# A change to a kernel

A Trainium2 kernel in raw Bass. Each change is traced through the code before it is run; then its result is given, and at the end why.

## The inputs

From the reference program:

~~~python
kernel_name = 'mk_seq_postln_d1_jaxref_r8_72d564'
_drawn_inputs = setup_inputs
def setup_inputs(seed: int=0):
    np.random.seed(seed)
    _w = jnp.asarray
    def _L0_attn_setup():
        import jax, jax.numpy as jnp
        import numpy as np
        EMBED_DIM = 256
        NUM_HEADS = 16
        HEAD_DIM = EMBED_DIM // NUM_HEADS
        BASE = 10000.0
        def rotate_half(x):
            half = x.shape[-1] // 2
            x1, x2 = (x[..., :half], x[..., half:])
            return jnp.concatenate([-x2, x1], axis=-1)
        def apply_rope(x, base=BASE):
            S, Dh = (x.shape[-2], x.shape[-1])
            inv_freq = 1.0 / base ** (jnp.arange(0, Dh, 2, dtype=jnp.float32) / Dh)
            t = jnp.arange(S, dtype=jnp.float32)
            freqs = jnp.einsum('i,j->ij', t, inv_freq)
            emb = jnp.concatenate([freqs, freqs], axis=-1)
            return x * jnp.cos(emb) + rotate_half(x) * jnp.sin(emb)
        key = jax.random.key(seed)
        ks = jax.random.split(key, 9)
        B, S, D = (2, 256, EMBED_DIM)
        xavier = lambda k, shape: jax.random.uniform(k, shape, jnp.float32, -1.0, 1.0) * float(np.sqrt(6.0 / (shape[0] + shape[1])))
        return {'x': jax.random.normal(ks[0], (B, S, D), jnp.float32), 'q_w': xavier(ks[1], (D, D)), 'k_w': xavier(ks[2], (D, D)), 'v_w': xavier(ks[3], (D, D)), 'q_b': jnp.zeros((D,), jnp.float32), 'k_b': jnp.zeros((D,), jnp.float32), 'v_b': jnp.zeros((D,), jnp.float32), 'out_w': xavier(ks[4], (D, D)), 'out_b': jnp.zeros((D,), jnp.float32)}
    _L0_attn_in = _L0_attn_setup()
    def _L0_ffn_setup():
        import jax, jax.numpy as jnp
        import numpy as np
        B, S, H, E, I, TOPK = (1, 128, 256, 16, 128, 2)
        SCALE = 1.0
        key = jax.random.key(seed)
        k0, k1, k2, k3 = jax.random.split(key, 4)
        hidden_states = jax.random.normal(k0, (B, S, H), dtype=jnp.float32)
        gate_w = jax.random.normal(k1, (E, H), dtype=jnp.float32) * 0.02
        gate_up_proj = jax.random.normal(k2, (E, H, 2 * I), dtype=jnp.float32) / np.sqrt(H)
        down_proj = jax.random.normal(k3, (E, I, H), dtype=jnp.float32) / np.sqrt(I)
        return {'hidden_states': hidden_states, 'gate_w': gate_w, 'gate_up_proj': gate_up_proj, 'down_proj': down_proj}
    _L0_ffn_in = _L0_ffn_setup()
    _d = {'L0_attn_x': _L0_attn_in['x'], 'L0_attn_q_w': _L0_attn_in['q_w'], 'L0_attn_k_w': _L0_attn_in['k_w'], 'L0_attn_v_w': _L0_attn_in['v_w'], 'L0_attn_q_b': _L0_attn_in['q_b'], 'L0_attn_k_b': _L0_attn_in['k_b'], 'L0_attn_v_b': _L0_attn_in['v_b'], 'L0_attn_out_w': _L0_attn_in['out_w'], 'L0_attn_out_b': _L0_attn_in['out_b'], 'L0_ffn_gate_w': _L0_ffn_in['gate_w'], 'L0_ffn_gate_up_proj': _L0_ffn_in['gate_up_proj'], 'L0_ffn_down_proj': _L0_ffn_in['down_proj']}
    _x0 = _d['L0_attn_x']
    _d['L0_attn_x'] = jax.random.normal(jax.random.fold_in(jax.random.key(seed), 1), (16, 256, 256), dtype=_x0.dtype)
    del _x0
    return _d
def setup_inputs(seed=0):
    import zlib
    import numpy as np
    out = dict(_drawn_inputs(seed))
    spreads = {'L0_attn_q_b': (0.0, 0.1),
     'L0_attn_k_b': (0.0, 0.1),
     'L0_attn_v_b': (0.0, 0.1),
     'L0_attn_out_b': (0.0, 0.1)}
    factors = {}
    for name, (base, spread) in spreads.items():
        noise = np.random.default_rng([zlib.crc32(name.encode()), seed]).standard_normal(out[name].shape)
        drawn = base * np.exp(spread * noise) if base else spread * noise
        out[name] = jnp.asarray(drawn.astype(out[name].dtype))
    for name, factor in factors.items():
        out[name] = (out[name] * factor).astype(out[name].dtype)
    return out
~~~

## The kernel

This version passes the check below. Parts that the changes do not touch are left out, as marked.

~~~python
from contextlib import ExitStack
import concourse.bass as bass
import numpy as np
from concourse import mybir
ALU = mybir.AluOpType
ACT = mybir.ActivationFunctionType
AX = mybir.AxisListType
F32 = mybir.dt.float32
BF16 = mybir.dt.bfloat16
F16 = mybir.dt.float16
I32 = mybir.dt.int32
U32 = mybir.dt.uint32
P = 128
B, S, D = 16, 256, 256
H, DH = 16, 16
E, I, TOPK = 16, 128, 2
TOK = B * S
TILES = TOK // P
KC = D // P
ST = S // P
EPS = 1e-5
SCALE = float(DH) ** -0.5
NBLK = (TOK * TOPK + E * (P - 1)) // P
NBLK += NBLK % 2
CAP = TOK + P
DEAD = NBLK - TOK * TOPK // P
SLOTS = E * CAP + DEAD * P
ROW = D + 2
GT = 4
GROUPS = TILES // GT
WARM_UP = 8
QROWS = 6 * DH
SROWS = QROWS + 2
CONST = {}
# ... lines 35 to 39 left out
NCONST = _at
ROTATION = 3 * S
UNITS = [
# ... lines 43 to 51 left out
NAMES = [u[1] for u in UNITS]
LAG = {u[1]: u[2] for u in UNITS}
BANK = {name: n % 2 for n, name in enumerate(NAMES)}
MAXLAG = 6
ITERATIONS = B + MAXLAG
ROUTE_STEPS = 6
TABLE_STEPS, TURN_STEPS, WEIGHT_STEPS = 13, 14, 19
CHUNKS = ([(0, GT // 2), (GT // 2, GT)] + [(t, t + GT) for t in range(GT, TILES - GT, GT)]
          + [(TILES - GT, TILES - GT // 2), (TILES - GT // 2, TILES)])
CHUNK_OF = [n for n, (a, b) in enumerate(CHUNKS) for _ in range(a, b)]
SUMS = 16
def runs(i, lag):
    return 0 <= i - lag < B
def build(nc, x, xT, wqkT, wvT, woT, gateT, bqk, bv, bo, gup, down, const, pads, out):
    x_t = x.rearrange("(t p) d -> p t d", p=P)
    out_t = out.rearrange("(t p) d -> p t d", p=P)
    xT_c = xT.rearrange("(c p) t -> p c t", p=P)
    xs_dram = nc.dram_tensor("xs_dram", (SLOTS, ROW), F32).ap()
    ys_dram = nc.dram_tensor("ys_dram", (TOK * TOPK + (E + DEAD) * P, D), F32).ap()
    ys_t = ys_dram[0:TOK * TOPK].rearrange("(t p k) d -> p t (k d)", p=P, k=TOPK)
    with ExitStack() as ctx:
        def sb(name, shape, dt=F32):
            return ctx.enter_context(nc.sbuf_tensor(name, shape, dt))
        def sem(name):
            return ctx.enter_context(nc.semaphore(name))
        cst = sb("cst", [P, NCONST])
        def c(name):
            a, b = CONST[name]
            return cst[:, a:b]
        before16 = sb("before16", [P, P], F16)
        ones16 = sb("ones16", [P, P], F16)
# ... lines 83 to 85 left out
        wo = sb("wo", [P, KC, D])
        gw = sb("gw", [P, KC, E])
        bqk_sb = sb("bqk_sb", [P, 4])
        bo_sb = sb("bo_sb", [P, D])
        xT_qk = sb("xT_qk", [P, 2, KC, S])
        xT_v = sb("xT_v", [P, 2, KC, S])
        xn = sb("xn", [P, ST, D])
        xb = sb("xb", [P, ST, D])
        rope_a = sb("rope_a", [P, 4, S])
        rope_b = sb("rope_b", [P, 4, S])
        planes = sb("planes", [P, 2, 4, 3, S], BF16)
        stacks = sb("stacks", [P, 3, 2, H, S], BF16)
        V = sb("V", [P, 2, ST, H, 32])
# ... lines 99 to 107 left out
        bv_cols = attnT[:, :, 0:P]
# ... lines 109 to 128 left out
        wgu = sb("wgu", [P, KC, E, 2 * I])
# ... lines 130 to 161 left out
        ps_score = ctx.enter_context(nc.psum_tensor("ps_score", [P, 2, 4, S], F32))
        ps_max = ctx.enter_context(nc.psum_tensor("ps_max", [P, 2, ST, S], F32))
        ps_unit = ctx.enter_context(nc.psum_tensor("ps_unit", [P, 2, 512], F32))
# ... lines 165 to 167 left out
        s_rot, s_const, s_wqk, s_w, s_experts = (sem("rotation_loaded"), sem("const_loaded"), sem("qk_weights_loaded"),
                                                 sem("weights_loaded"), sem("experts_loaded"))
        s_setup, s_setup_pool = sem("setup_vector"), sem("setup_pool")
        s_xqk = [sem(f"xT_qk_loaded{u}") for u in range(2)]
        s_xv = [sem(f"xT_v_loaded{u}") for u in range(2)]
        s_xn = sem("xn_loaded")
        s_stack = [sem(f"stack_loaded{u}") for u in range(3)]
        s_mrows = [sem(f"max_rows_loaded{g}") for g in range(2)]
        filled = {n: sem(f"filled_{n}") for n in NAMES}
# ... lines 177 to 180 left out
        s_bias, s_bo = sem("v_bias_projected"), sem("out_bias_ready")
# ... lines 182 to 193 left out
        s_pad, s_padded, s_be = sem("pad_rows_known"), sem("pad_rows_written"), sem("block_table_ready")
# ... lines 195 to 206 left out
        s_out = sem("out_written")
        def unit(name, dt=F32):
            bank = ps_unit[:, BANK[name], :]
            return bank if dt == F32 else bank.bitcast(dt)
        def wait_bank(pe, i, name):
            n = NAMES.index(name)
            for back in range(1, len(UNITS) * (MAXLAG + 2)):
                m = n - back
                turn = i + (m // len(UNITS))
                other = NAMES[m % len(UNITS)]
                if BANK[other] == BANK[name] and runs(turn, LAG[other]):
                    if turn >= 0:
                        b = turn - LAG[other]
                        if other[:2] == "qk":
                            pe.wait_ge(s_swap[int(other[2])], 2 * b + 2)
                        else:
                            pe.wait_ge(emptied[other], b + 1)
                    return
        def is_filled(engine, b, name):
            engine.wait_ge(filled[name], b + 1)
        def was_emptied(engine, b, name):
            engine.wait_ge(emptied[name], b + 1)
        N_W_DMA = 5
        STACK_DMAS = 24
        WGU_AT = range(5, 13)
        SETUP_AT = ((1, 7), (2, 2), (2, 6))
        BY_DVE = (0,)
        BY_ACT = (0,)
        PAIRS = 6
        PAIR_AT = (0, 3, 5)
        ROPE = 5
        HALF = DH // 2
        X = AX.X
        def stack_plane(engine, b, j, l):
            engine.wait_ge(s_high[j], b + 1)
            if l:
                engine.wait_ge(s_rope[j], ROPE * b + 3 + l)
            for half in range(2):
                for n in range(3 - l):
                    at = half * PAIRS + (PAIR_AT[l] + n if j else PAIR_AT[n] + l)
                    engine.dma_start(stacks[at:QROWS:2 * PAIRS, b % 3, j], planes[:, b % 2, 2 * j + half, l, :]
                                     ).then_inc(s_stack[b % 3], 16)
        def part(b, j):
            return ps_score[:, 0, 0:2].rearrange("p c t -> p (c t)") if (b, j) == (0, 1) else unit(f"qk{j}")
        block = ctx.enter_context(nc.Block())
        @block.sync
        def _(sp):
            sp.dma_start(wqk[:], wqkT.rearrange("(c p) n -> p c n", p=P)).then_inc(s_wqk, 16)
            sp.dma_start(xT_qk[:, 0], xT_c[:, :, 0:S]).then_inc(s_xqk[0], 16)
            sp.dma_start(bqk_sb[:], bqk).then_inc(s_wqk, 16)
            sp.dma_start(cst[:, 0:ROTATION], const[:, 0:ROTATION]).then_inc(s_rot, 16)
            sp.dma_start(xT_qk[:, 1], xT_c[:, :, S:2 * S]).then_inc(s_xqk[1], 16)
            sp.dma_start(cst[:, ROTATION:], const[:, ROTATION:]).then_inc(s_const, 16)
            for dst, src in ((wv[:], wvT.rearrange("(c p) n -> p c n", p=P)),
                             (wo[:], woT.rearrange("(c p) n -> p c n", p=P)),
                             (gw[:], gateT.rearrange("(c p) n -> p c n", p=P)), (bv_cols, bv.rearrange("(c p) n -> p c n", p=P)), (bo_sb[:], bo)):
                sp.dma_start(dst, src).then_inc(s_w, 16)
            for i in range(ITERATIONS):
                u = i % 2
                if i >= 1 and runs(i + 1, 0):
                    sp.wait_ge(filled["qk1"], i)
                    sp.dma_start(xT_qk[:, 1 - u], xT_c[:, :, (i + 1) * S:(i + 2) * S]).then_inc(s_xqk[1 - u], 16)
                if runs(i, 1):
                    if i >= 3:
                        sp.wait_ge(filled["vv"], i - 2)
                    sp.dma_start(xT_v[:, 1 - u], xT_c[:, :, (i - 1) * S:i * S]).then_inc(s_xv[1 - u], 16)
                if runs(i, 1):
                    if i >= 4:
                        sp.wait_ge(s_score, 8 * (i - 3))
# ... lines 276 to 278 left out
                    if i >= 4:
                        sp.wait_ge(s_xb, i - 3)
                    sp.dma_start(xn[:], x_t[:, (i - 3) * ST:(i - 2) * ST, :]).then_inc(s_xn, 16)
                if runs(i, 1) and i - 1 not in BY_ACT:
                    for l in range(3):
                        stack_plane(sp, i - 1, 1, l)
                if i in WGU_AT:
                    n = i - WGU_AT[0]
                    chunk, e = n // 4, (n % 4) * (E // 4)
                    sp.dma_start(wgu[:, chunk, e:e + E // 4],
                                 gup[e:e + E // 4, chunk * P:(chunk + 1) * P, :].rearrange("e p f -> p e f")
                                 ).then_inc(s_experts, 16)
                if i == WGU_AT[-1] + 1:
                    sp.dma_start(xs_dram[E * CAP:, :], pads[E * P:, :]).then_inc(s_padded, 16)
                if i == B + 1:
                    sp.wait_ge(s_score, 8 * (B - 2))
                    sp.dma_start(wdn, down.rearrange("e p h -> p e h")).then_inc(s_experts, 16)
            sp.wait_ge(s_pad, 1)
            for e in range(0, E, 2):
                at = sp.value_load(pad_i[0:1, e:e + 1], min_val=0, max_val=E * CAP)
                sp.dma_start(xs_dram[bass.ds(at, P), :], pads[e * P:(e + 1) * P, :]).then_inc(s_padded, 16)
            def load(b):
                u8 = b % 8
                at = sp.value_load(tab_i[0:1, 1, b:b + 1], min_val=0, max_val=SLOTS - P)
                if b >= 8:
                    sp.wait_ge(s_xt, b - 7)
                    sp.wait_ge(s_answer, b - 7)
                sp.dma_start(xg[:, u8, :], xs_dram[bass.ds(at, P), :]).then_inc(s_xg[u8], 16)
            sp.wait_ge(s_be, 1)
            sp.wait_ge(s_padded, 16 * (E + 1))
            sp.wait_ge(s_scat, 16 * TOPK * TILES)
            for b in range(NBLK):
                load(b)
# ... lines 312 to 317 left out
            for a, b in CHUNKS:
                sp.wait_ge(s_o, b)
                sp.dma_start(out_t[:, a:b, :], x1[:, a:b, 0:D]).then_inc(s_out, 16)
            sp.wait_ge(s_out, 16 * len(CHUNKS))
        @block.gpsimd
        def _(pool):
            pool.memset(half_neg[:], -0.5).then_inc(s_setup_pool, 1)
            pool.memset(V[:], 0.0).then_inc(s_setup_pool, 1)
            pool.wait_ge(s_setup_pool, 2)
            pool.memset(V[:, :, :, :, DH:DH + 1], 1.0).then_inc(s_setup_pool, 1)
            def running_sums(b):
                pool.wait_ge(s_chosen, b + 1)
                for t in range(ST):
                    n = ST * b + t
                    pool.wait_ge(s_running, n + 1)
                    pool.tensor_tensor(running16[:, n + 1], running16[:, n], chosen16[:, b % 2, t],
                                       ALU.add).then_inc(s_running, 1)
            def place_rows(b, t):
                pool.wait_ge(s_slot, b + 1)
                pool.wait_ge(s_first, b + 1)
                for k in range(TOPK):
                    pool.indirect_dma_start(out=xs_dram,
                                            out_offset=bass.IndirectOffsetOnAxis(ap=slot_i[:, ST * b + t, k:k + 1], axis=0),
                                            in_=x1[:, ST * b + t, :], in_offset=None).then_inc(s_scat, 16)
            def turn(b, j):
                two = slice(2 * j, 2 * j + 2)
                pool.wait_ge(s_swap[j], 2 * b + 2)
                pool.tensor_tensor(rope_b[:, two], rope_b[:, two], c("sin").rearrange("p (c t) -> p c t", c=2),
                                   ALU.mult).then_inc(s_rope[j], 1)
                pool.wait_ge(s_cos[j], 2 * b + 2)
                pool.wait_ge(s_rope[j], ROPE * b + 1)
                pool.tensor_tensor(rope_a[:, two], rope_a[:, two], rope_b[:, two], ALU.add).then_inc(s_rope[j], 1)
            def split(b, j):
                two = slice(2 * j, 2 * j + 2)
                pool.wait_ge(s_high[j], b + 1)
                pool.tensor_tensor(rope_b[:, two], rope_a[:, two], planes[:, b % 2, two, 0], ALU.subtract).then_inc(s_rope[j], 1)
                pool.wait_ge(s_rope[j], ROPE * b + 3)
                pool.tensor_scalar(planes[:, b % 2, two, 1], rope_b[:, two], 1.0, 0.0, ALU.mult, ALU.add).then_inc(s_rope[j], 1)
                pool.wait_ge(s_rope[j], ROPE * b + 4)
                pool.tensor_tensor(planes[:, b % 2, two, 2], rope_b[:, two], planes[:, b % 2, two, 1],
                                   ALU.subtract).then_inc(s_rope[j], 1)
            def residual(b):
                pool.wait_ge(s_xn, 16 * b + 16)
                if b >= 1:
                    pool.wait_ge(emptied["op"], b)
                else:
                    pool.wait_ge(s_bo, 1)
                pool.tensor_tensor(xb[:], xn[:], bo_sb[:].unsqueeze(1).to_broadcast([P, ST, D]),
                                   ALU.add).then_inc(s_xb, 1)
            def scale_and_shift(b):
                pool.wait_ge(s_mom, ST * b + ST)
                pool.tensor_scalar(vareps[:], moments[:, :, 1], 1.0, EPS, ALU.mult, ALU.add).then_inc(s_ve, 1)
                if b >= 1:
                    pool.wait_ge(s_x1, ST * b)
                pool.tensor_scalar(shift[:], moments[:, :, 0], -1.0, 0.0, ALU.mult, ALU.add).then_inc(s_ve, 1)
                pool.wait_ge(s_ve, 2 * b + 2)
                pool.tensor_tensor(rstd[:], vareps[:], half_neg[:, 0:ST], ALU.pow).then_inc(s_rstd, 1)
                pool.wait_ge(s_rstd, b + 1)
                pool.tensor_tensor(shift[:], shift[:], rstd[:], ALU.mult).then_inc(s_shift, 1)
            pool.wait_ge(s_rot, 16)
            for i in range(ITERATIONS):
                if runs(i, 1):
                    split(i - 1, 0)
                if i == 2:
                    pool.wait_ge(s_const, 16)
                    pool.tensor_copy(x1[:, :, D], c("answer")).then_inc(s_setup_pool, 1)
                    pool.tensor_copy(running16[:, 0], c("first")).then_inc(s_running, 1)
                if runs(i, 6):
# ... lines 386 to 407 left out
            for n, (a, b) in enumerate(CHUNKS):
                pool.wait_ge(s_zm, b)
                pool.tensor_scalar(z_var[:, a:b], z_moments[:, a:b, 1], 1.0, EPS, ALU.mult, ALU.add).then_inc(s_zv, 1)
                pool.tensor_scalar(z_shift[:, a:b], z_moments[:, a:b, 0], -1.0, 0.0, ALU.mult, ALU.add).then_inc(s_zv, 1)
                pool.wait_ge(s_zv, 2 * n + 2)
                pool.tensor_tensor(z_rs[:, a:b], z_var[:, a:b], half_neg[:, 0:b - a], ALU.pow).then_inc(s_zr, 1)
# ... lines 414 to 416 left out
        def _(act):
            def empty(b, name, dst, src):
                is_filled(act, b, name)
                nc.scalar.copy(dst, src).then_inc(emptied[name], 1)
            def exp(b, pair):
                slot = pair % 4
                act.wait_ge(s_score, 8 * b + pair + 1)
                if pair >= 4:
                    act.wait_ge(filled[f"pv{(pair - 4) // 2}"], b + 1)
                elif b >= 1:
                    act.wait_ge(filled[f"pv{(pair + 4) // 2}"], b)
                nc.scalar.activation(probs[:, slot], ps_score[:, pair % 2], ACT.Exp, scale=SCALE).then_inc(s_exp, 1)
            def exchange(b, j):
                act.wait_ge(s_cos[j], 2 * b + 2)
                if b >= 1:
                    act.wait_ge(s_rope[j], ROPE * b)
                for half in range(2):
                    n = 2 * j + half
                    nc.scalar.activation(rope_b[:, 2 * j + 1 - half, :], part(b, j)[:, half * S:half * S + S],
                                         ACT.Identity, bias=bqk_sb[:, n:n + 1]).then_inc(s_swap[j], 1)
            def high_plane(b, j):
                act.wait_ge(s_rope[j], ROPE * b + 2)
                if b >= 2:
                    act.wait_ge(s_stack[(b - 2) % 3], 16 * STACK_DMAS * ((b - 2) // 3 + 1))
                two = slice(2 * j, 2 * j + 2)
                nc.scalar.copy(planes[:, b % 2, two, 0], rope_a[:, two]).then_inc(s_high[j], 1)
            def maxima_twice(b, g):
                act.wait_ge(s_red, 16 * b + 8 * g + 8)
                nc.scalar.copy(max_twice[:, :, g].rearrange("p t (l h) -> p t l h", l=2),
                               negmax[:, :, g].unsqueeze(2).to_broadcast([P, ST, 2, 8])).then_inc(s_twice, 1)
            def maxima_high(b, g):
                is_filled(act, b, f"mt{g}")
                nc.scalar.copy(max_hi[:, g, :], unit(f"mt{g}")[0:16, 0:S]).then_inc(s_mhi, 1)
            def maxima_rows(b, g):
                was_emptied(act, b, f"mt{g}")
                act.dma_start(stacks[QROWS:SROWS, b % 3, 0, 8 * g:8 * g + 8, :], mT[:, g, :]).then_inc(s_mrows[g], 16)
            def v_out(b):
                if b >= 2:
                    act.wait_ge(filled["pv3"], b - 1)
                elif b == 0:
                    act.wait_ge(s_setup_pool, 3)
                empty(b, "vv", V[:, b % 2, :, :, 0:DH], unit("vv").rearrange("p (t h d) -> p t h d", t=ST, h=H))
            def pv_out(b, g):
                if b >= 2:
                    act.wait_ge(filled["tr1"], b - 1)
                empty(b, f"pv{g}", outT[:, b % 2, g, :], unit(f"pv{g}")[:, 0:S])
            def turned_out(b, name, dst):
                empty(b, name, dst, unit(name).rearrange("p (c t) -> p c t", c=KC))
            def normalise(b):
                act.wait_ge(s_shift, b + 1)
                for t in range(ST):
                    nc.scalar.activation(x1[:, ST * b + t, 0:D], y[:, t, :], ACT.Identity, scale=rstd[:, t:t + 1],
                                         bias=shift[:, t:t + 1]).then_inc(s_x1, 1)
            def exp_of_logits(b):
                is_filled(act, b, "lg")
                if b >= 1:
                    act.wait_ge(s_route, ROUTE_STEPS * (b - 1) + 1)
                nc.scalar.activation(sig[:], unit("lg")[:, 0:ST * E].rearrange("p (t e) -> p t e", t=ST),
                                     ACT.Exp, scale=-1.0).then_inc(emptied["lg"], 1)
            def first_expert(b):
                act.wait_ge(s_route, ROUTE_STEPS * b + 5)
                nc.scalar.copy(x1[:, ST * b:ST * b + ST, D + 1], best_i[:, :, 0]).then_inc(s_first, 1)
            for i in range(ITERATIONS):
                for step in range(8):
# ... lines 481 to 491 left out
                    elif step == 1:
                        if runs(i, 3):
                            maxima_rows(i - 3, 1)
                        if runs(i, 1):
                            high_plane(i - 1, 1)
                            if i - 1 in BY_ACT:
                                for l in range(3):
                                    stack_plane(act, i - 1, 1, l)
                        if runs(i, 5):
                            exp_of_logits(i - 5)
                    elif step == 2:
# ... lines 503 to 535 left out
            for e in range(1, E, 2):
                at = act.value_load(pad_i[0:1, e:e + 1], min_val=0, max_val=E * CAP)
                act.dma_start(xs_dram[bass.ds(at, P), :], pads[e * P:(e + 1) * P, :]).then_inc(s_padded, 16)
            def xT_out(b, u):
                act.wait_ge(s_xt, b + 1)
                if b >= 2:
                    act.wait_ge(s_gu, b - 1)
                nc.scalar.copy(xgT[:, u].rearrange("p c t -> p (c t)"), ps_score[:, 0, 2 * u, :]).then_inc(s_xte, 1)
            def silu(b, u):
                act.wait_ge(s_gu, b + 1)
                if b >= 2:
                    act.wait_ge(s_in, b - 1)
                nc.scalar.activation(sg[:, u, :], ps_score[:, 1, 2 * u, 0:P], ACT.Silu).then_inc(s_sg, 1)
            def blk(k):
                if k < NBLK:
                    xT_out(k, k % 2)
                if k >= 1:
                    silu(k - 1, (k - 1) % 2)
            def diagonal(n):
                t, k = n // TOPK, n % TOPK
                nc.scalar.activation(diags[n], c("ident"), ACT.Identity, scale=w_top[:, k, t:t + 1]).then_inc(s_diag, 1)
# ... lines 557 to 565 left out
        @block.vector
        def _(dve):
            V_ = nc.vector
            pair = float(np.array([0x3F803F80], np.uint32).view(np.float32)[0])
            k_rows = stacks[QROWS:P, :, 1].rearrange("p a h t -> p a (h t)").bitcast(F32)
            def setup(n):
                V_.memset(k_rows[:, n], pair).then_inc(s_setup, 1)
                if n == 2:
                    V_.memset(ones16[:], 1.0).then_inc(s_setup, 1)
                    dve.wait_ge(s_const, 16)
                    V_.tensor_copy(before16[:], c("before")).then_inc(s_setup, 1)
            def turn(b, j):
                two = slice(2 * j, 2 * j + 2)
                dve.wait_ge(s_swap[j], 2 * b + 2)
                V_.tensor_tensor(rope_b[:, two], rope_b[:, two], c("sin").rearrange("p (c t) -> p c t", c=2),
                                 ALU.mult).then_inc(s_rope[j], 1)
                dve.wait_ge(s_cos[j], 2 * b + 2)
                dve.wait_ge(s_rope[j], ROPE * b + 1)
                V_.tensor_tensor(rope_a[:, two], rope_a[:, two], rope_b[:, two], ALU.add).then_inc(s_rope[j], 1)
            def split(b, j):
                two = slice(2 * j, 2 * j + 2)
                dve.wait_ge(s_high[j], b + 1)
                V_.tensor_tensor(rope_b[:, two], rope_a[:, two], planes[:, b % 2, two, 0], ALU.subtract).then_inc(s_rope[j], 1)
                dve.wait_ge(s_rope[j], ROPE * b + 3)
                V_.tensor_copy(planes[:, b % 2, two, 1], rope_b[:, two]).then_inc(s_rope[j], 1)
                dve.wait_ge(s_rope[j], ROPE * b + 4)
                V_.tensor_tensor(planes[:, b % 2, two, 2], rope_b[:, two], planes[:, b % 2, two, 1],
                                 ALU.subtract).then_inc(s_rope[j], 1)
            def reduce_head(b, h):
                dve.wait_ge(s_max, 16 * b + h + 1)
                if b >= 1 and h % 8 == 0:
                    dve.wait_ge(s_twice, 2 * (b - 1) + h // 8 + 1)
                V_.tensor_reduce(negmax[:, :, h // 8, h % 8], ps_max[:, h % 2], X, ALU.max, negate=True).then_inc(s_red, 1)
            def turn_cos(b, j):
                is_filled(dve, b, f"qk{j}")
                if b >= 1:
                    dve.wait_ge(s_rope[j], ROPE * (b - 1) + 3)
                for half in range(2):
                    n = 2 * j + half
                    V_.scalar_tensor_tensor(out=rope_a[:, n, :], in0=part(b, j)[:, half * S:half * S + S],
                                            scalar=bqk_sb[:, n:n + 1], in1=c("cos"), op0=ALU.add,
                                            op1=ALU.mult).then_inc(s_cos[j], 1)
            def maxima_split(b, g):
                name = f"mt{g}"
                dve.wait_ge(s_mhi, 2 * b + g + 1)
                if b >= 1:
                    dve.wait_ge(s_mrows[g], 16 * b)
                V_.scalar_tensor_tensor(out=mT[:, g, :], in0=max_hi[:, g, :], scalar=c("lower")[0:16, :],
                                        in1=unit(name)[0:16, 0:S], op0=ALU.mult, op1=ALU.add).then_inc(emptied[name], 1)
            def weigh(b, t):
                name = f"tr{t}"
                is_filled(dve, b, name)
                sums = unit(name).rearrange("p (h j) -> p h j", j=32)
                V_.reciprocal(inv[:, t, :], sums[:, :, DH:DH + 1].rearrange("p h j -> p (h j)")).then_inc(s_inv, 1)
                dve.wait_ge(s_inv, ST * b + t + 1)
                V_.tensor_tensor(attn[:, t].rearrange("p (h d) -> p h d", h=H), sums[:, :, 0:DH],
                                 inv[:, t, :].unsqueeze(2).to_broadcast([P, H, DH]), ALU.mult).then_inc(emptied[name], 1)
            def add_residual(b):
                is_filled(dve, b, "op")
                dve.wait_ge(s_xb, b + 1)
                if b >= 1:
                    dve.wait_ge(s_x1, ST * b)
                V_.tensor_tensor(y[:], unit("op").rearrange("p (t d) -> p t d", t=ST), xb[:],
                                 ALU.add).then_inc(emptied["op"], 1)
            def statistics(b):
                was_emptied(dve, b, "op")
                for t in range(ST):
                    V_.bn_stats(stats[:, t, :], y[:, t, :]).then_inc(s_stats, 1)
                for t in range(ST):
                    dve.wait_ge(s_stats, ST * b + t + 1)
                    V_.bn_aggr(moments[:, t, :], stats[:, t, :]).then_inc(s_mom, 1)
            def slots(b):
                is_filled(dve, b, "ps")
                V_.tensor_tensor(placed[:], unit("ps")[:, 0:ST * E].rearrange("p (t e) -> p t e", t=ST)
                                 .unsqueeze(2).to_broadcast([P, ST, TOPK, E]), picked[:], ALU.mult).then_inc(emptied["ps"], 1)
                was_emptied(dve, b, "ps")
                V_.tensor_reduce(slot_i[:, ST * b:ST * b + ST, :], placed[:], X, ALU.max).then_inc(s_slot, 1)
            def order_of_chances(b):
                dve.wait_ge(emptied["lg"], b + 1)
                V_.tensor_scalar(odds[:], sig[:], -1.0, -1.0, ALU.mult, ALU.add).then_inc(s_route, 1)
            def best_chances(b):
                dve.wait_ge(s_route, ROUTE_STEPS * b + 1)
                for t in range(ST):
                    V_.max(best[:, ST * b + t, :], odds[:, t, :]).then_inc(s_route, 1)
            def best_experts(b):
                dve.wait_ge(s_route, ROUTE_STEPS * b + 3)
                if b >= 1:
                    dve.wait_ge(s_first, b)
                for t in range(ST):
                    V_.max_index(best_i[:, t, :], best[:, ST * b + t, :], odds[:, t, :]).then_inc(s_route, 1)
            def pick(b):
                dve.wait_ge(s_route, ROUTE_STEPS * b + 5)
                V_.tensor_tensor(picked[:], c("expert").unsqueeze(1).unsqueeze(1).to_broadcast([P, ST, TOPK, E]),
                                 best_i[:, :, 0:TOPK].unsqueeze(3).to_broadcast([P, ST, TOPK, E]),
                                 ALU.is_equal).then_inc(s_route, 1)
            def choose(b):
                dve.wait_ge(s_route, ROUTE_STEPS * b + 6)
                if b >= 2:
                    dve.wait_ge(filled["ps"], b - 1)
                    dve.wait_ge(s_running, ST * (b - 1) + 1)
                V_.tensor_tensor(chosen16[:, b % 2], picked[:, :, 0], picked[:, :, 1], ALU.add).then_inc(s_chosen, 1)
            dve.wait_ge(s_wqk, 32)
            dve.wait_ge(s_rot, 16)
            for i in range(ITERATIONS):
                if i in BY_DVE:
                    turn_cos(i, 0)
                    turn_cos(i, 1)
                    turn(i, 1)
                if i - 1 in BY_DVE:
                    split(i - 1, 1)
                if i == 2:
                    dve.wait_ge(s_bias, 1)
                    V_.tensor_tensor(bo_sb[:], ps_score[:, 1, 0, :], bo_sb[:], ALU.add).then_inc(s_bo, 1)
                for step in range(8):
                    if runs(i, 2):
                        reduce_head(i - 2, 2 * step)
# ... lines 682 to 689 left out
                        add_residual(i - 4)
                    elif step == 6 and runs(i, 5):
                        pick(i - 5)
                    elif (i, step) in SETUP_AT:
                        setup(SETUP_AT.index((i, step)))
                    elif step == 7 and runs(i, 5):
                        choose(i - 5)
                    if runs(i, 2):
# ... lines 698 to 718 left out
            def done(ins):
                table_steps[0] += 1
                ins.then_inc(s_table, 1)
                dve.wait_ge(s_table, table_steps[0])
# ... lines 723 to 749 left out
            def gated(b, u):
                dve.wait_ge(s_sg, b + 1)
                if b >= 2:
                    dve.wait_ge(s_it, b - 1)
                V_.tensor_tensor(inter[:, u, :], ps_score[:, 1, 2 * u, I:2 * I], sg[:, u, :], ALU.mult).then_inc(s_in, 1)
            def interT_out(b, u):
                dve.wait_ge(s_it, b + 1)
                if b >= 2:
                    dve.wait_ge(s_y, b - 1)
                V_.tensor_copy(interT[:, u, :], ps_max[:, u, 0, 0:P]).then_inc(s_ite, 1)
            def answer_rows(b):
                u8, u4 = b % 8, b % 4
                dve.wait_ge(s_xg[u8], 2 * (b - u8) + 16)
                if b >= 4:
                    dve.wait_ge(s_ys[u4], 4 * (b - u4))
                V_.scalar_tensor_tensor(out=answer_i[:, u4:u4 + 1], in0=xg[:, u8, D + 1:D + 2],
                                        scalar=expert_of[:, b:b + 1], in1=xg[:, u8, D:D + 1],
                                        op0=ALU.is_equal, op1=ALU.add).then_inc(s_answer, 1)
            def y_out(b):
                u, u4 = b % 2, b % 4
                dve.wait_ge(s_y, b + 1)
                if b >= 4:
                    dve.wait_ge(s_ys[u4], 4 * (b - u4))
                V_.tensor_copy(yb[:, u4, :], ps_unit[:, u, 0:D]).then_inc(s_ye, 1)
# ... lines 774 to 789 left out
        def _(pe):
            T = nc.tensor
            ident = c("ident")
            def scores(b, pair):
                if pair % 4 == 0:
                    pe.wait_ge(s_mrows[pair // 4], 16 * b + 16)
                if 8 * b + pair >= 2:
                    pe.wait_ge(s_exp, 8 * b + pair - 1)
                for n in range(2):
                    head = 2 * pair + n
                    for kt in range(ST):
                        mm = T.matmul(ps_score[:, pair % 2, 2 * n + kt, :],
                                      stacks[0:SROWS, b % 3, 1, head, kt * P:(kt + 1) * P],
                                      stacks[0:SROWS, b % 3, 0, head, :], start=True, stop=True)
                mm.then_inc(s_score, 1)
            def max_scores(b, head):
                if head == 0:
                    pe.wait_ge(s_stack[b % 3], 16 * STACK_DMAS * (b // 3 + 1))
                if 16 * b + head >= 2:
                    pe.wait_ge(s_red, 16 * b + head - 1)
                for qt in range(ST):
                    mm = T.matmul(ps_max[:, head % 2, qt, :],
                                  stacks[0:QROWS, b % 3, 0, head, qt * P:(qt + 1) * P],
                                  stacks[0:QROWS, b % 3, 1, head, :], start=True, stop=True)
                mm.then_inc(s_max, 1)
            def fill(i, name):
                b = i - LAG[name]
                par = b % 2
                if (b, name) != (0, "qk1"):
                    wait_bank(pe, i, name)
                if name[:2] == "qk":
                    j = int(name[2])
                    pe.wait_ge(s_xqk[par], 8 * (b - par) + 16)
                    for n in range(2 * j, 2 * j + 2):
                        for k in range(KC):
                            mm = T.matmul(part(b, j)[:, (n % 2) * S:(n % 2) * S + S], wqk[:, k, n * P:(n + 1) * P],
                                          xT_qk[:, par, k, :], start=(k == 0), stop=(k == KC - 1))
                elif name == "vv":
                    pe.wait_ge(s_xv[par], 8 * (b - par) + 16)
                    for t in range(ST):
                        for k in range(KC):
                            mm = T.matmul(unit(name)[:, t * D:(t + 1) * D], xT_v[:, par, k, t * P:(t + 1) * P],
                                          wv[:, k, :], start=(k == 0), stop=(k == KC - 1))
                elif name[:2] == "mt":
                    g = int(name[2])
# ... lines 835 to 869 left out
                elif name == "ps":
# ... lines 871 to 874 left out
                    mm = T.matmul(place, ones16[:], running16[:, ST * b:ST * b + ST].rearrange("p t e -> p (t e)"),
                                  start=False, stop=True)
                mm.then_inc(filled[name], 1)
            pe.wait_ge(s_wqk, 32)
            for i in range(ITERATIONS):
                if i == 2:
                    pe.wait_ge(s_w, 16 * N_W_DMA)
                    pe.wait_ge(s_const, 16)
                    for k in range(KC):
                        mm = T.matmul(ps_score[:, 1, 0, :], bv_cols[:, k], wo[:, k, :], start=(k == 0), stop=(k == KC - 1))
                    mm.then_inc(s_bias, 1)
                if i == 3:
                    pe.wait_ge(s_bo, 1)
                    pe.wait_ge(s_setup, 5)
                    pe.wait_ge(s_setup_pool, 4)
                for step in range(8):
                    units = [name for s, name, lag in UNITS if s == step and runs(i, lag)]
                    if runs(i, 3):
# ... lines 893 to 898 left out
            pe.wait_ge(s_running, TILES + 1)
            T.matmul(ps_max[:, 0, 0, 0:E], ones16[:], running16[:, TILES], start=True, stop=True).then_inc(s_count, 1)
            pe.wait_ge(s_table, TABLE_STEPS)
            for n in range(2):
                mm = T.transpose(ps_score[0:1, 1, n, 0:P], tab_f[:, n:n + 1], ident)
            mm.then_inc(s_turned, 1)
            pe.wait_ge(s_table, TURN_STEPS)
            T.matmul(ps_score[:, 0, 0, 0:P], ones16[:], turn16[:], start=True, stop=True).then_inc(s_turned, 1)
            for _ in range(WARM_UP):
                T.matmul(ps_max[:, 1, 1], ident, cst[:, 0:S], start=True, stop=True)
            pe.wait_ge(s_be, 1)
            pe.wait_ge(s_of, 1)
            pe.wait_ge(s_experts, 16 * (len(WGU_AT) + 1))
            offset = {}
            def expert(b):
                return pe.value_load(tab_i[0:1, 0, b:b + 1], min_val=0, max_val=(E - 1) * D)
            for k in range(NBLK + 3):
                if 0 <= k - 1 < NBLK:
                    offset[k - 1] = expert(k - 1)
                if k < NBLK:
# ... lines 919 to 922 left out
                    for n in range(KC):
                        mm = T.transpose(ps_score[:, 0, 2 * u, n * P:(n + 1) * P], xg[:, u8, n * P:(n + 1) * P], ident)
                    mm.then_inc(s_xt, 1)
                if 0 <= k - 1 < NBLK:
                    b, u = k - 1, (k - 1) % 2
# ... lines 928 to 947 left out
            def x1_into_sum(t):
                if t >= SUMS:
                    pe.wait_ge(s_o, (t - SUMS) // 2 * 2 + 2)
                T.matmul(sums[t % SUMS], ident, x1[:, t, 0:D], start=True, stop=False)
            def answers_into_sum(t):
                g, m = t // GT, t % GT
                if t in first_of_chunk:
                    pe.wait_ge(s_yt[CHUNK_OF[t]], 16)
                for k in range(TOPK):
                    mm = T.matmul(sums[t % SUMS], diags[TOPK * t + k], answers[g % 2][:, g // 2, m, (1 - k) * D:(2 - k) * D],
                                  start=False, stop=(k == TOPK - 1))
                mm.then_inc(s_sum, 1)
# ... lines 960 to 971 left out
    def put(name, v):
        lo, hi = CONST[name]
        a[:, lo:hi] = np.asarray(v, np.float32).reshape(-1, hi - lo)
# ... lines 975 to 994 left out
def pad_rows():
    a = np.zeros(((E + DEAD) * P, ROW), np.float32)
    a[:, D] = TOK * TOPK + np.arange((E + DEAD) * P)
    a[:, D + 1] = E
    return a
def kernel(L0_attn_x, L0_attn_q_w, L0_attn_k_w, L0_attn_v_w, L0_attn_q_b, L0_attn_k_b, L0_attn_v_b,
# ... lines 1001 to 1003 left out
    def arr(v):
        return np.ascontiguousarray(v)
    def by_dim(w):
        w = np.asarray(w)
        return w.reshape(H, 2, DH // 2, -1).transpose(1, 2, 0, 3).reshape(w.shape)
# ... lines 1009 to 1026 left out
    args = [nc.dram_tensor(f"in_{name}", a.shape, mybir.dt.from_np(a.dtype), kind="ExternalInput").ap()
            for name, a in arrays.items()]
    out = nc.dram_tensor("out", (TOK, D), F32, kind="ExternalOutput").ap()
# ... lines 1030 to 1033 left out
~~~

## The check

Each version is built for the chip and then run in the instruction-level simulator with its race detector on. The run must end, and the outputs must be finite and agree with the reference within bounds. A version can fail by a data race, a semaphore race, a deadlock, NaN or inf, wrong values, a read of memory that it has not written, or a refusal by the build. The simulator fills memory that was never written with NaN and refuses most reads of bytes that still belong to an earlier tile.

## Change 1, to the kernel above

~~~diff
--- before.py
+++ after.py
@@ -87,8 +87,7 @@
         gw = sb("gw", [P, KC, E])
         bqk_sb = sb("bqk_sb", [P, 4])
         bo_sb = sb("bo_sb", [P, D])
-        xT_qk = sb("xT_qk", [P, 2, KC, S])
-        xT_v = sb("xT_v", [P, 2, KC, S])
+        xT_b = sb("xT_b", [P, 4, KC, S])
         xn = sb("xn", [P, ST, D])
         xb = sb("xb", [P, ST, D])
         rope_a = sb("rope_a", [P, 4, S])
@@ -168,8 +167,7 @@
         s_rot, s_const, s_wqk, s_w, s_experts = (sem("rotation_loaded"), sem("const_loaded"), sem("qk_weights_loaded"),
                                                  sem("weights_loaded"), sem("experts_loaded"))
         s_setup, s_setup_pool = sem("setup_vector"), sem("setup_pool")
-        s_xqk = [sem(f"xT_qk_loaded{u}") for u in range(2)]
-        s_xv = [sem(f"xT_v_loaded{u}") for u in range(2)]
+        s_xT = [sem(f"xT_loaded{u}") for u in range(4)]
         s_xn = sem("xn_loaded")
         s_stack = [sem(f"stack_loaded{u}") for u in range(3)]
         s_mrows = [sem(f"max_rows_loaded{g}") for g in range(2)]
@@ -228,10 +226,10 @@
             engine.wait_ge(emptied[name], b + 1)
         N_W_DMA = 5
         STACK_DMAS = 24
-        WGU_AT = range(5, 13)
-        SETUP_AT = ((1, 7), (2, 2), (2, 6))
-        BY_DVE = (0,)
-        BY_ACT = (0,)
+        WGU_AT = (0, 0, 0, 0, 4, 5, 6, 7)
+        PADS_AT = range(5, 13)
+        BY_DVE = (0, 1)
+        BY_ACT = (0, 1)
         PAIRS = 6
         PAIR_AT = (0, 3, 5)
         ROPE = 5
@@ -247,29 +245,25 @@
                     engine.dma_start(stacks[at:QROWS:2 * PAIRS, b % 3, j], planes[:, b % 2, 2 * j + half, l, :]
                                      ).then_inc(s_stack[b % 3], 16)
         def part(b, j):
-            return ps_score[:, 0, 0:2].rearrange("p c t -> p (c t)") if (b, j) == (0, 1) else unit(f"qk{j}")
+            return ps_score[:, b, 0:2].rearrange("p c t -> p (c t)") if b in BY_DVE and j else unit(f"qk{j}")
         block = ctx.enter_context(nc.Block())
         @block.sync
         def _(sp):
             sp.dma_start(wqk[:], wqkT.rearrange("(c p) n -> p c n", p=P)).then_inc(s_wqk, 16)
-            sp.dma_start(xT_qk[:, 0], xT_c[:, :, 0:S]).then_inc(s_xqk[0], 16)
+            sp.dma_start(xT_b[:, 0], xT_c[:, :, 0:S]).then_inc(s_xT[0], 16)
             sp.dma_start(bqk_sb[:], bqk).then_inc(s_wqk, 16)
             sp.dma_start(cst[:, 0:ROTATION], const[:, 0:ROTATION]).then_inc(s_rot, 16)
-            sp.dma_start(xT_qk[:, 1], xT_c[:, :, S:2 * S]).then_inc(s_xqk[1], 16)
+            sp.dma_start(xT_b[:, 1], xT_c[:, :, S:2 * S]).then_inc(s_xT[1], 16)
             sp.dma_start(cst[:, ROTATION:], const[:, ROTATION:]).then_inc(s_const, 16)
             for dst, src in ((wv[:], wvT.rearrange("(c p) n -> p c n", p=P)),
                              (wo[:], woT.rearrange("(c p) n -> p c n", p=P)),
                              (gw[:], gateT.rearrange("(c p) n -> p c n", p=P)), (bv_cols, bv.rearrange("(c p) n -> p c n", p=P)), (bo_sb[:], bo)):
                 sp.dma_start(dst, src).then_inc(s_w, 16)
             for i in range(ITERATIONS):
-                u = i % 2
                 if i >= 1 and runs(i + 1, 0):
-                    sp.wait_ge(filled["qk1"], i)
-                    sp.dma_start(xT_qk[:, 1 - u], xT_c[:, :, (i + 1) * S:(i + 2) * S]).then_inc(s_xqk[1 - u], 16)
-                if runs(i, 1):
                     if i >= 3:
                         sp.wait_ge(filled["vv"], i - 2)
-                    sp.dma_start(xT_v[:, 1 - u], xT_c[:, :, (i - 1) * S:i * S]).then_inc(s_xv[1 - u], 16)
+                    sp.dma_start(xT_b[:, (i + 1) % 4], xT_c[:, :, (i + 1) * S:(i + 2) * S]).then_inc(s_xT[(i + 1) % 4], 16)
                 if runs(i, 1):
                     if i >= 4:
                         sp.wait_ge(s_score, 8 * (i - 3))
@@ -279,17 +273,19 @@
                     if i >= 4:
                         sp.wait_ge(s_xb, i - 3)
                     sp.dma_start(xn[:], x_t[:, (i - 3) * ST:(i - 2) * ST, :]).then_inc(s_xn, 16)
-                if runs(i, 1) and i - 1 not in BY_ACT:
-                    for l in range(3):
+                if runs(i, 1):
+                    for l in range(1 if i - 1 in BY_ACT else 0, 3):
                         stack_plane(sp, i - 1, 1, l)
-                if i in WGU_AT:
-                    n = i - WGU_AT[0]
-                    chunk, e = n // 4, (n % 4) * (E // 4)
-                    sp.dma_start(wgu[:, chunk, e:e + E // 4],
-                                 gup[e:e + E // 4, chunk * P:(chunk + 1) * P, :].rearrange("e p f -> p e f")
-                                 ).then_inc(s_experts, 16)
-                if i == WGU_AT[-1] + 1:
-                    sp.dma_start(xs_dram[E * CAP:, :], pads[E * P:, :]).then_inc(s_padded, 16)
+                for n, at in enumerate(WGU_AT):
+                    if at == i:
+                        chunk, e = n // 4, (n % 4) * (E // 4)
+                        sp.dma_start(wgu[:, chunk, e:e + E // 4],
+                                     gup[e:e + E // 4, chunk * P:(chunk + 1) * P, :].rearrange("e p f -> p e f")
+                                     ).then_inc(s_experts, 16)
+                if i in PADS_AT:
+                    n = DEAD * P // len(PADS_AT)
+                    a = (i - PADS_AT[0]) * n
+                    sp.dma_start(xs_dram[E * CAP + a:E * CAP + a + n, :], pads[E * P + a:E * P + a + n, :]).then_inc(s_padded, 16)
                 if i == B + 1:
                     sp.wait_ge(s_score, 8 * (B - 2))
                     sp.dma_start(wdn, down.rearrange("e p h -> p e h")).then_inc(s_experts, 16)
@@ -305,7 +301,7 @@
                     sp.wait_ge(s_answer, b - 7)
                 sp.dma_start(xg[:, u8, :], xs_dram[bass.ds(at, P), :]).then_inc(s_xg[u8], 16)
             sp.wait_ge(s_be, 1)
-            sp.wait_ge(s_padded, 16 * (E + 1))
+            sp.wait_ge(s_padded, 16 * (E + len(PADS_AT)))
             sp.wait_ge(s_scat, 16 * TOPK * TILES)
             for b in range(NBLK):
                 load(b)
@@ -325,6 +321,10 @@
             pool.memset(V[:], 0.0).then_inc(s_setup_pool, 1)
             pool.wait_ge(s_setup_pool, 2)
             pool.memset(V[:, :, :, :, DH:DH + 1], 1.0).then_inc(s_setup_pool, 1)
+            pair = float(np.array([0x3F803F80], np.uint32).view(np.float32)[0])
+            k_rows = stacks[QROWS:P, :, 1].rearrange("p a h t -> p a (h t)").bitcast(F32)
+            pool.wait_ge(s_setup_pool, 3)
+            pool.memset(k_rows, pair).then_inc(s_setup_pool, 1)
             def running_sums(b):
                 pool.wait_ge(s_chosen, b + 1)
                 for t in range(ST):
@@ -374,6 +374,7 @@
                 pool.tensor_tensor(rstd[:], vareps[:], half_neg[:, 0:ST], ALU.pow).then_inc(s_rstd, 1)
                 pool.wait_ge(s_rstd, b + 1)
                 pool.tensor_tensor(shift[:], shift[:], rstd[:], ALU.mult).then_inc(s_shift, 1)
+            pool.wait_ge(s_setup_pool, 4)
             pool.wait_ge(s_rot, 16)
             for i in range(ITERATIONS):
                 if runs(i, 1):
@@ -495,8 +496,7 @@
                         if runs(i, 1):
                             high_plane(i - 1, 1)
                             if i - 1 in BY_ACT:
-                                for l in range(3):
-                                    stack_plane(act, i - 1, 1, l)
+                                stack_plane(act, i - 1, 1, 0)
                         if runs(i, 5):
                             exp_of_logits(i - 5)
                     elif step == 2:
@@ -566,14 +566,10 @@
         @block.vector
         def _(dve):
             V_ = nc.vector
-            pair = float(np.array([0x3F803F80], np.uint32).view(np.float32)[0])
-            k_rows = stacks[QROWS:P, :, 1].rearrange("p a h t -> p a (h t)").bitcast(F32)
-            def setup(n):
-                V_.memset(k_rows[:, n], pair).then_inc(s_setup, 1)
-                if n == 2:
-                    V_.memset(ones16[:], 1.0).then_inc(s_setup, 1)
-                    dve.wait_ge(s_const, 16)
-                    V_.tensor_copy(before16[:], c("before")).then_inc(s_setup, 1)
+            def setup():
+                V_.memset(ones16[:], 1.0).then_inc(s_setup, 1)
+                dve.wait_ge(s_const, 16)
+                V_.tensor_copy(before16[:], c("before")).then_inc(s_setup, 1)
             def turn(b, j):
                 two = slice(2 * j, 2 * j + 2)
                 dve.wait_ge(s_swap[j], 2 * b + 2)
@@ -667,15 +663,16 @@
             dve.wait_ge(s_wqk, 32)
             dve.wait_ge(s_rot, 16)
             for i in range(ITERATIONS):
+                if i - 1 in BY_DVE:
+                    split(i - 1, 1)
                 if i in BY_DVE:
                     turn_cos(i, 0)
                     turn_cos(i, 1)
                     turn(i, 1)
-                if i - 1 in BY_DVE:
-                    split(i - 1, 1)
                 if i == 2:
+                    setup()
                     dve.wait_ge(s_bias, 1)
-                    V_.tensor_tensor(bo_sb[:], ps_score[:, 1, 0, :], bo_sb[:], ALU.add).then_inc(s_bo, 1)
+                    V_.tensor_tensor(bo_sb[:], ps_score[:, 1, 2, :], bo_sb[:], ALU.add).then_inc(s_bo, 1)
                 for step in range(8):
                     if runs(i, 2):
                         reduce_head(i - 2, 2 * step)
@@ -690,8 +687,6 @@
                         add_residual(i - 4)
                     elif step == 6 and runs(i, 5):
                         pick(i - 5)
-                    elif (i, step) in SETUP_AT:
-                        setup(SETUP_AT.index((i, step)))
                     elif step == 7 and runs(i, 5):
                         choose(i - 5)
                     if runs(i, 2):
@@ -815,20 +810,19 @@
             def fill(i, name):
                 b = i - LAG[name]
                 par = b % 2
-                if (b, name) != (0, "qk1"):
+                if not (b in BY_DVE and name == "qk1"):
                     wait_bank(pe, i, name)
                 if name[:2] == "qk":
                     j = int(name[2])
-                    pe.wait_ge(s_xqk[par], 8 * (b - par) + 16)
+                    pe.wait_ge(s_xT[b % 4], 16 * (b // 4 + 1))
                     for n in range(2 * j, 2 * j + 2):
                         for k in range(KC):
                             mm = T.matmul(part(b, j)[:, (n % 2) * S:(n % 2) * S + S], wqk[:, k, n * P:(n + 1) * P],
-                                          xT_qk[:, par, k, :], start=(k == 0), stop=(k == KC - 1))
+                                          xT_b[:, b % 4, k, :], start=(k == 0), stop=(k == KC - 1))
                 elif name == "vv":
-                    pe.wait_ge(s_xv[par], 8 * (b - par) + 16)
                     for t in range(ST):
                         for k in range(KC):
-                            mm = T.matmul(unit(name)[:, t * D:(t + 1) * D], xT_v[:, par, k, t * P:(t + 1) * P],
+                            mm = T.matmul(unit(name)[:, t * D:(t + 1) * D], xT_b[:, b % 4, k, t * P:(t + 1) * P],
                                           wv[:, k, :], start=(k == 0), stop=(k == KC - 1))
                 elif name[:2] == "mt":
                     g = int(name[2])
@@ -881,12 +875,12 @@
                     pe.wait_ge(s_w, 16 * N_W_DMA)
                     pe.wait_ge(s_const, 16)
                     for k in range(KC):
-                        mm = T.matmul(ps_score[:, 1, 0, :], bv_cols[:, k], wo[:, k, :], start=(k == 0), stop=(k == KC - 1))
+                        mm = T.matmul(ps_score[:, 1, 2, :], bv_cols[:, k], wo[:, k, :], start=(k == 0), stop=(k == KC - 1))
                     mm.then_inc(s_bias, 1)
                 if i == 3:
                     pe.wait_ge(s_bo, 1)
-                    pe.wait_ge(s_setup, 5)
-                    pe.wait_ge(s_setup_pool, 4)
+                    pe.wait_ge(s_setup, 2)
+                    pe.wait_ge(s_setup_pool, 5)
                 for step in range(8):
                     units = [name for s, name, lag in UNITS if s == step and runs(i, lag)]
                     if runs(i, 3):
~~~

### Trace

1. Hunks in order:
- `xT_qk`/`xT_v` (two slots each) become `xT_b [P,4,KC,S]`; total bytes are equal.
- `s_xqk`/`s_xv` become four `s_xT`.
- `WGU_AT` is a tuple, `PADS_AT` is new, `BY_DVE` and `BY_ACT` gain 1, `SETUP_AT` goes.
- `part` puts (0,1) and (1,1) in `ps_score[:, b, 0:2]`.
- SP loads one xT per batch, issues planes 1–2 for `BY_ACT`, loads wgu early and splits the dead pads in 8.
- The `k_rows` memset moves from DVE to Pool; setup counts change.
- ACT issues only plane 0 for batches 0, 1.
- DVE runs `split` before `turn_cos`; `setup()` is at i=2; the bias read moves to `ps_score[:,1,2]`.
- PE skips `wait_bank` for (1,"qk1"), uses `s_xT`, drops the vv load wait, moves the bias product and waits 2 and 5 at i=3.

2. xT slots. The prologue fills slots 0 and 1; SP i=1 loads batch 2 and i=2 batch 3. At i=3 batch 4 goes to slot 0 after `filled["vv"] >= 1`, so vv(0) is done. At i=14 batch 15 goes to slot 3 after `>= 12`, vv(11) done. Is qk(b) also done reading? PE issues qk(b) at iteration b, before vv(b), and the Trainium skill's page "TensorE: Matmul & The Clock Gate" states that matmuls start and complete in program order. The reload is therefore safe.

3. vv has no load wait now. Does anything order its read of `xT_b[:, b % 4]`? `fill(b,"qk0")` waited `s_xT[b%4] >= 16*(b//4+1)` earlier on the same PE. For b=0 that is 16, b=5 gives 32 on slot 1, b=15 gives 64 on slot 3. The four loads of a slot are serialised by step 2, so counts cannot mix. vv cannot precede qk of its own batch: wv is only waited through `s_w` at i=2, so the passing code has vv at i=2 or later for batch 0.

4. Could SP stall on vv(i-3) and starve PE? The earlier text held the same `filled["vv"] >= i-2` at the same SP iteration, ahead of that iteration's stacks. The load issued behind it serves PE iteration i+1. No cycle arises there.

5. `part(1,1)`. `ps_score[:,1,0:2]` spans bytes 4096–6143 of a partition's tensor: a single bank. The bias product at `[:,1,2]` starts at 6144, in the next bank, so PE may write it while DVE or ACT reads part(1,1). DVE and ACT do not meet: `exchange` waits `s_cos[1] >= 4`.

6. Who overwrites part(1,1)? `scores(0,1)` at i=3. PE first waits `s_bo >= 1`, which DVE raises at i=2. Before that DVE ran `turn(1,1)`, which waits `s_swap[1] >= 4` and `s_cos[1] >= 4`. So all four reads are finished, and the same `s_bo` releases the bias bank.

7. The skipped `wait_bank` for (1,"qk1"). A later user of that `ps_unit` bank may wait only `s_swap[1] >= 4`, standing in for an occupant that never was there. Could it miss an older occupant? At i=1 only units of lag 0 or 1 exist; vv is excluded by step 3, and the attention, max and route units follow stacks at lag 2. So only a qk0 could be there. UNITS is left out; if qk0 shares the bank, its readers are `turn_cos(1,0)`, ahead of `turn_cos(1,1)` on DVE, and `exchange(1,0)`, whose place is left out. Adjacent names in UNITS alternate banks by `n % 2`. The printed lines show no violation.

8. DVE order. i=0: `turn_cos(0,0)`, `(0,1)`, `turn(0,1)` gives s_rope[1]=2. i=1: `split(0,1)` waits `s_high[1] >= 1` and raises s_rope[1] to 5, then `turn_cos(1,1)` waits `>= 3`. With the old order that would have blocked itself, so the swap closes it. `exchange(1,1)` waits `>= 5`. `turn(1,1)` gives 6 and 7; `high_plane(1,1)` waits 7; `split(1,1)` at i=2 gives 8, 9, 10. Pool's later share starts through `exchange(2,1)`, which waits 10. If Pool's left-out lines test `BY_DVE`, the work is done once.

9. Does `split(1,1)` at the head of DVE i=2 close a circle? It waits for ACT `high_plane(1,1)` at i=2 step 1. At i=1 ACT cannot have `exchange(1,0)` before `high_plane(0,1)`: the old text also put `split(0,1)` ahead of `turn_cos(1,·)`, and that would have hung. New at i=2 is that `reduce_head(0,·)` stands behind `split(1,1)`, and PE `max_scores` from head 2 needs `s_red`. Only an ACT step-0 item that needs PE past head 2 would close a cycle; those lines are left out. Maxima of g=0 need eight reductions, so they cannot sit there. This stays the one place unsettled.

10. Stack counts. Per j: 2·(3+2+1)=12 DMAs, 24 in all. For batches 0, 1 with j=1: ACT gives 6, SP gives 4+2=6. SP's `s_rope[j] >= ROPE*b+3+l` is 4 or 5 for b=0 and 9 or 10 for b=1, matching plane 1 and plane 2 in `split`. `max_scores` still waits 384. Slots 0 and 1 are fresh for these batches, so ACT needs no recycling wait.

11. Pool setup. half_neg 1, V 2, ones column 3 after waiting 2, `k_rows` 4 after waiting 3, x1 column 5. `v_out(0)` waits 3, still met only by V's column. PE waits 5 before the first `scores`, covering `k_rows`. The memset covers partitions 96–127 of j=1; stack DMAs end at 95 and `maxima_rows` writes j=0. The memset is fp32 on SBUF over 32 by 3 by 2048: legal for Pool. `place_rows` follows `s_slot`, hence PE's wait of 5.

12. DVE setup: two increments, PE waits 2. `s_const` is loaded long before. `bo_sb` is loaded before `s_bias`, since PE waited `s_w` 80.

13. wgu: eight entries plus wdn make 144, equal to `16*(len(WGU_AT)+1)`. n=0..3 gives chunk 0, n=4..7 chunk 1. `wgu` is its own tensor; whether a left-out view borrows it early is not shown.

14. Pads: 8192+2032=10224, //128=79, made even 80; DEAD=16, 2048 rows, 256 per DMA, eight DMAs cover all. SP waits 16·24. Expert pads end by e·CAP+TOK+P, so they do not touch these rows.

15. SP's removed `u`: the three left-out lines sit between the `s_score` wait and the `s_xb` wait, and no printed SP line reads `u`.

16. No fault follows from the printed lines. The riskiest new access is `part(1,1)` in the score bank, closed by `turn(1,1)`'s `s_swap` wait ahead of `s_bo`. The remaining risk is step 9's hang. A pass is forecast.

Verdict before the run: it passes the check (chance of passing: 79 in 100).

### Result

The version passed the check. It also gave the right result on a Trainium2 chip.

## Why change 1 passed

A near version failed with a data race:

~~~text
RaceCondition: Serialization hazard (Pool instruction with Q7 core 6 writing SBUF partitions 96-111 then Pool instruction with Q7 core 0 writing SBUF partitions 96-111): the earlier instruction is Pool instruction #7 and engine Pool is only synchronized with Pool instructions through #6 when the current instruction issues; two Q7 cores both reading, or both writing, the same 16 SBUF partitions at the same time can corrupt data and hang the Pool engine (seen on trn2 hardware). Make the Pool engine wait for the earlier instruction's completion before it issues the current one.
Earlier instruction:
[cut]
~~~

From that version to this one:

~~~diff
--- before.py
+++ after.py
@@ -324,4 +324,5 @@
             pair = float(np.array([0x3F803F80], np.uint32).view(np.float32)[0])
             k_rows = stacks[QROWS:P, :, 1].rearrange("p a h t -> p a (h t)").bitcast(F32)
+            pool.wait_ge(s_setup_pool, 3)
             pool.memset(k_rows, pair).then_inc(s_setup_pool, 1)
             def running_sums(b):
@@ -374,4 +375,5 @@
                 pool.wait_ge(s_rstd, b + 1)
                 pool.tensor_tensor(shift[:], shift[:], rstd[:], ALU.mult).then_inc(s_shift, 1)
+            pool.wait_ge(s_setup_pool, 4)
             pool.wait_ge(s_rot, 16)
             for i in range(ITERATIONS):
~~~

The place most easily broken is the `k_rows` memset, which the change moves from DVE to Pool. `pool.memset(V[:, :, :, :, DH:DH + 1], 1.0)` starts at partition 0, so Q7 core 6 writes partitions 96-111. `k_rows` starts at `QROWS` = 96, so there core 0 writes those partitions. The bytes are different tensors, but the message's rule forbids two cores both reading, or both writing, the same 16 partitions at the same time. The Trainium skill's GPSIMD page adds that consecutive Pool instructions are no barrier between cores.

`pool.wait_ge(s_setup_pool, 3)` orders the two. The near version lacked it. Its message names core 6 then core 0 on 96-111, with Pool synchronized through #6 and the earlier write at #7. That fits `wait_ge(s_setup_pool, 2)` having covered only the first two memsets; the pair is therefore likely the ones column and `k_rows`, since the ids are not mapped to lines.

`pool.wait_ge(s_setup_pool, 4)` covers the reverse: `k_rows` on core 0, then a later Pool instruction from partition 0 using core 6. A version lacking only that wait is not run. In the kernel before the change DVE wrote `k_rows`, so this Pool pair did not exist.

The trace in hindsight. The forecast was right. The recounts agree: 384 for the stacks, 144 for the experts, 2048 pad rows in eight DMAs, bytes 4096–6143 for `part(1,1)`.

Step 11 came nearest the deciding place: it notes `k_rows` "4 after waiting 3" and partitions 96–127, but uses them only for semaphore counts and bytes. It does not ask which Q7 cores write partitions 96–111, and the wait for 4 ahead of the loop is not mentioned. Step 16 named `part(1,1)` as riskiest instead.

Steps 7, 9 and 13 leaned on left-out lines. The pass settles for this program step 9's hang doubt, the bank doubt of step 7 and the `wgu` view of step 13.

To carry over. When a write moves to Pool and its operand starts at a partition other than 0, work out which Q7 cores touch each group of 16 partitions. Check for a completion wait between it and its Pool neighbours on both sides, even where the bytes differ.
